# A change to a kernel

A Trainium2 kernel in raw Bass. Each change is traced through the code before it is run; then its result is given, and at the end why.

## The inputs

From the reference program:

~~~python
kernel_name = 'mk_gnn_preln_d4_gnn_r32_cd4fd2'
~~~

The reference program's inputs, by name, type and shape:

~~~text
x: float32 [3125, 64]
src: int32 [53125]
dst: int32 [53125]
edge_attr_64: float32 [53125, 64]
edge_weight: float32 [53125]
L1_gnn_W: float32 [64, 64]
L1_gnn_b: float32 [64]
L2_gnn_W_self: float32 [64, 64]
L2_gnn_W_neigh: float32 [64, 64]
L3_gnn_msg_W1: float32 [192, 128]
L3_gnn_msg_b1: float32 [128]
L3_gnn_msg_W2: float32 [128, 64]
L3_gnn_msg_b2: float32 [64]
L3_gnn_node_W1: float32 [128, 128]
L3_gnn_node_b1: float32 [128]
L3_gnn_node_W2: float32 [128, 64]
L3_gnn_node_b2: float32 [64]
L3_gnn_ln_scale: float32 [64]
L3_gnn_ln_offset: float32 [64]
~~~

## The kernel

This version passes the check below. Parts that the changes do not touch are left out, as marked.

~~~python
from contextlib import ExitStack
import concourse.bass as bass
from concourse import mybir
F32 = mybir.dt.float32
F16 = mybir.dt.float16
BF16 = mybir.dt.bfloat16
I32 = mybir.dt.int32
ALU = mybir.AluOpType
ACT = mybir.ActivationFunctionType
AX = mybir.AxisListType
N = 3125
E = 53125
D = 64
HID = 128
P = 128
NC = -(-N // P)
# ... lines 17 to 21 left out
G = 4
Q = 4
# ... lines 24 to 28 left out
W = 128
# ... lines 30 to 33 left out
PW = 20
PC = NC * PW
PS = 8
ITB = PAIRS // PS
AW = N - 1 + PW
# ... lines 39 to 42 left out
TK = T + KC
LOW = 2048.0
NOWHERE = 4000
# ... lines 46 to 51 stand in the diff
PIECES = (slice(0, 7), slice(7, 13), slice(13, 19), slice(19, NC))
BANKS = tuple(slice(4 * k, min(4 * k + 4, NC)) for k in range(ROUNDS))
THR = SUBS * NC
FILLS = 10
IT1 = 12
NB = (T - IT1 * Q * G) // (2 * PS)
T1 = IT1 * Q * G
# ... lines 59 to 61 left out
SUMS1 = Q * IT1 + PS * NB
assert NB == IT1 + 2 and NB % 2 == 0
assert PAIRS == PS * ITB and AW % 2 == 0 and AW >= WIDE and THR >= NC
GP = 125
PASS_DEG, PASS_L0, PASS_L1, PASS_L2, PASS_L3 = 0, 1, 4, 5, 6
NPASS = 7
def general_path(nc, sem, base_row, x, src, dst, edge_attr, edge_weight, w1, b1, w2s, w2n, mw1, mb1, mw2, mb2,
                 nw1, nb1, nw2, nb2, ln_scale, ln_offset, out):
    with ExitStack() as ctx:
        def sb(name, shape, dt=F32):
            return ctx.enter_context(nc.sbuf_tensor(name, shape, dt))
# ... lines 73 to 87 left out
        iota_p = sb("general_iota_p", [P, 1])
# ... lines 89 to 109 left out
        hs = sb("general_hs", [GP, NC, D])
# ... lines 111 to 126 left out
        X = sb("general_X", [P, Q, G, 2 * D])
# ... lines 128 to 135 left out
        msg = sb("general_msg", [P, 2, G, D])
        big = ctx.enter_context(nc.psum_tensor("general_big", [P, 4, 512], F32))
        seg = ctx.enter_context(nc.psum_tensor("general_seg", [P, 4, 512], F32))
# ... lines 139 to 143 left out
        gathered = [sem(f"gathered{q}") for q in range(Q)]
# ... lines 145 to 157 left out
        acc_step = sem("acc_step")
# ... lines 159 to 162 left out
        rstd_in, rstd_out = sem("rstd_in"), sem("rstd_out")
        gathers_begun = sem("gathers_begun")
        tail_loaded = sem("tail_loaded")
        ev = sem
        def on_sync(sp):
# ... lines 168 to 187 left out
            sp.dma_start(pr_table[N:N + W, :], ident[:, :]).then_inc(ev("pr_stored"), 16)
# ... lines 189 to 192 left out
            sp.dma_start(pr_table[0:N, :].rearrange("(p c) h -> p c h", c=NC), pr_sb[:, :, :]).then_inc(ev("pr_stored"), 16)
            sp.wait_ge(ev("pr_stored"), 32)
            sp.wait_ge(drel_stored, 32)
            def l3_loads(it, q, base, edges):
                sp.wait_ge(seg_done[q], 1 + PASS_L3 * IT + it)
                if edges == G * P:
                    sp.dma_start(X[:, q, :, D:2 * D],
                                 edge_attr[bass.ds(base * P, G * P), :].rearrange("(j e) d -> e j d", e=P)).then_inc(edges_loaded[q], 16)
                else:
                    whole = edges // P
                    sp.dma_start(X[:, q, 0:whole, D:2 * D],
                                 edge_attr[base * P:(base + whole) * P, :].rearrange("(j e) d -> e j d", e=P)).then_inc(tail_loaded, 16)
                    sp.wait_ge(tail_loaded, 16)
                    sp.dma_start(X[0:edges - whole * P, q, whole, D:2 * D],
                                 edge_attr[(base + whole) * P:E, :]).then_inc(edges_loaded[q], 16)
                sp.dma_start(drel_bc[:, q, :], drel_flat[bass.ds(base * P, G * P)].partition_broadcast(P)).then_inc(drel_loaded[q], 16)
# ... lines 209 to 211 left out
                for j in range(G):
                    sp.dma_start(prw[:, q, j, :], pr_table[bass.ds(nodes[j], W), :]).then_inc(prw_loaded[q], 16)
# ... lines 214 to 221 left out
        def on_gpsimd(pool):
# ... lines 223 to 226 left out
            pool.iota(iota_i[:, :], [[1, P]], base=0, channel_multiplier=0).then_inc(pool_chain, 1)
            pool.iota(iota_ip[:, :], [[1, 1]], base=0, channel_multiplier=1).then_inc(pool_chain, 1)
            pool.wait_ge(pool_chain, 3)
            pool.affine_select(out=ident[:, :], in_=ident[:, :], compare_op=ALU.not_equal, fill=1.0,
                               base=0, pattern=[[-1, P]], channel_multiplier=1).then_inc(fills, 1)
            pool.tensor_copy(iota_row[:, :], iota_i[:, :]).then_inc(fills, 1)
            pool.tensor_copy(iota_p[:, :], iota_ip[:, :]).then_inc(fills, 1)
# ... lines 234 to 236 left out
            pool.memset(X[:, :, :, :], 0.0).then_inc(fills, 1)
            def powers(k):
                pool.wait_ge(rstd_in, k)
                pool.tensor_tensor(st_b[:, :], st_a[:, :], neg_half[0:GP, :], ALU.pow).then_inc(rstd_out, 1)
            def gathers(g):
                pool.wait_ge(table_stored, 16 * (g + 1))
                with pool.Fori(0, IT) as it:
                    for q in range(Q):
                        pool.wait_ge(idx_ready[q], g * IT + it + 1)
                        pool.wait_ge(seg_done[q], 1 + (g + 1) * IT + it)
                        pool.sem_inc(gathers_begun, 1)
                        for j in range(G):
                            pool.indirect_dma_start(
                                out=X[:, q, j, 0:D], out_offset=None, in_=table,
                                in_offset=bass.IndirectOffsetOnAxis(ap=idx[:, q, j:j + 1], axis=0)).then_inc(gathered[q], 16)
# ... lines 252 to 264 left out
        def evacuate_h(act, layer):
            for k in range(ROUNDS):
                chunks = min(4, NC - 4 * k)
                act.wait_ge(ev(f"h_ps_{layer}"), k + 1)
                nc.scalar.copy(h_t[:, 4 * k:4 * k + chunks, :],
                               seg[0:D, k % 4, 0:chunks * GP].rearrange("d (c p) -> d c p", p=GP)).then_inc(ev(f"h_t_{layer}"), 1)
        def on_scalar(act):
            for free in x_t_ready + hid_ready + msg_ready:
                act.sem_inc(free, 1)
            def copy_idx(n, g, it, q):
                act.wait_ge(seg_done[q], 1 + n)
                nc.scalar.copy(idx[:, q, :], src_i[:, bass.ds(it * (Q * G) + q * G, G)]).then_inc(idx_ready[q], 1)
            act.wait_ge(ev("edge_cols"), 3)
            act.wait_ge(fills, 7)
            with act.Fori(0, IT) as it:
                for q in range(Q):
                    act.wait_ge(seg_done[q], 1 + it)
                    nc.scalar.copy(ow[:, q, :, 1], wcol[:, bass.ds(it * (Q * G) + q * G, G)]).then_inc(ev(f"ow_ready{q}"), 1)
# ... lines 283 to 476 left out
        def on_vector(dve):
# ... lines 478 to 480 left out
            def link(op):
                links[0] += 1
                op.then_inc(dve_chain, 1)
                dve.wait_ge(dve_chain, links[0])
# ... lines 485 to 488 left out
            def invsqrt():
                pows[0] += 1
                dve.wait_ge(rstd_out, pows[0])
            def normalize(dst_, src_):
# ... lines 493 to 497 left out
                dve.tensor_scalar(st_a[:, :], st_c[:, :], 1.0 / D, EPS, ALU.mult, ALU.add).then_inc(rstd_in, 1)
# ... lines 499 to 505 left out
            def edge_pass(n, weighted=False, acc=acc_t, rows=D, l3=False):
                with dve.Fori(0, IT) as it:
                    for q in range(Q):
                        base = it * (Q * G) + q * G
# ... lines 510 to 518 left out
                        if l3:
                            dve.wait_ge(drel_loaded[q], (it + 1) * 16)
                            dve.tensor_scalar(onehot_t[:, q, :], drel_bc[:, q, :], iota_p[:, 0:1], None, ALU.is_equal).then_inc(onehot_t_ready[q], 1)
                    for q in range(Q):
                        base = it * (Q * G) + q * G
                        bank = q % 2 if l3 else q
# ... lines 525 to 528 left out
                        for j in range(G):
                            dve.wait_ge(acc_step, Q * G + n * T + base + j)
                            window = acc[:, bass.ds(nodes[j], W)]
                            dve.tensor_tensor(window, window, seg[0:rows, bank, j * W:(j + 1) * W], ALU.add).then_inc(acc_step, 1)
            dve.wait_ge(ld_edges, 9 * 16)
            dve.tensor_copy(src_t[:, :, :], raw_src[:, :, :]).then_inc(ev("src_t_ready"), 1)
            dve.tensor_tensor(drel_t[:, :, :], raw_dst[:, :, :], raw_dst[:, :, 0:1].broadcast_to([P, 4, P]), ALU.subtract).then_inc(ev("drel_t_ready"), 1)
# ... lines 536 to 552 left out
            dve.tensor_copy(st_a[:, :], rdeg[:, :]).then_inc(rstd_in, 1)
# ... lines 554 to 562 left out
            dve.tensor_scalar(st_a[:, :], st_c[:, :], 1.0, None, ALU.add).then_inc(rstd_in, 1)
# ... lines 564 to 567 left out
            for g in range(3):
                clear_acc()
                dve.sem_inc(table_ready, 1)
# ... lines 571 to 582 left out
            dve.sem_inc(table_ready, 1)
# ... lines 584 to 587 left out
            for k in range(ROUNDS):
                chunks = min(4, NC - 4 * k)
                dve.wait_ge(ev("conv1_ps"), k + 1)
                dve.tensor_copy(h_t[:, 4 * k:4 * k + chunks, :],
                                seg[0:D, k % 4, 0:chunks * GP].rearrange("d (c p) -> d c p", p=GP)).then_inc(ev("conv1_t"), 1)
# ... lines 593 to 599 left out
            dve.sem_inc(table_ready, 1)
            dve.sem_inc(ev("h_L2"), 1)
# ... lines 602 to 606 left out
            dve.wait_ge(ev("neigh_out"), 1)
# ... lines 608 to 613 left out
            dve.sem_inc(table_ready, 1)
            dve.sem_inc(ev("h_L3"), 1)
# ... lines 616 to 622 left out
            dve.tensor_tensor(xs[:, :, :], xs[:, :, :], hs[:, :, :], ALU.add).then_inc(ev("out_ready"), 1)
        return {'sync': on_sync, 'gpsimd': on_gpsimd, 'scalar': on_scalar, 'tensor': on_tensor, 'vector': on_vector}
def dense_path(nc, sem, base_row, pair_row, x, src, dst, edge_attr, edge_weight, w1, b1, w2s, w2n, mw1, mb1, mw2, mb2,
               nw1, nb1, nw2, nb2, ln_scale, ln_offset, out):
    with ExitStack() as ctx:
        def sb(name, shape, dt=F32):
            return ctx.enter_context(nc.sbuf_tensor(name, shape, dt))
# ... lines 630 to 636 left out
        def carve(phase, n):
            at = carved[phase]
            carved[phase] = at + n
            assert at + n <= NC * AW // 2
            return a_words[:, at:at + n]
# ... lines 642 to 655 left out
        iota_p = sb("iota_p", [P, 1])
# ... lines 657 to 659 left out
        iota_r = sb("iota_r", [P, PC], F16)
# ... lines 661 to 695 left out
        hs = h_nb[:, :, D:2 * D]
# ... lines 697 to 716 left out
        X = carve("l3", Q * G * 2 * D).rearrange("p (q j d) -> p q j d", q=Q, j=G)
        onehot3 = carve("l3", Q * G * GW).rearrange("p (q j w) -> p q j w", q=Q, j=G)
        onehot_t = carve("l3", Q * G * P // 2)[0:RP, :].bitcast(BF16).rearrange("p (q e) -> p q e", q=Q)
        drel_bc = carve("l3", Q * G * P)[0:RP, :].rearrange("p (q e) -> p q e", q=Q)
        prw = carve("l3", Q * HID // 2)[0:RP, :].bitcast(BF16).rearrange("p (q h) -> p q h", q=Q)
        x_t = carve("l3", 2 * G * P).rearrange("p (r e) -> p r e", r=2)
        hid_t = carve("l3", 2 * G * P).rearrange("p (r e) -> p r e", r=2)
# ... lines 724 to 729 stand in the diff
        ones_bf = carve("l3", P // 2).bitcast(BF16)
        mb1_sb = carve("l3", 1)
        mw2_sb = carve("l3", D)
        mb2_bc = carve("l3", G * D)
        mb2_rest = carve("l3", G * D)
        mb2_parts = carve("l3", 3 * G * D // 2).bitcast(BF16).rearrange("p (k d) -> p k d", k=3)
        mb2_sum = carve("l3", G * D // 2).bitcast(BF16)
        nw1_ah = carve("l3", HID)
        nb1_sb = carve("l3", 1)
# ... lines 739 to 746 left out
        def carve1(n):
            at = place[0]
# ... lines 749 to 760 left out
        seg = ctx.enter_context(nc.psum_tensor("seg", [P, 4, 512], F32))
# ... lines 762 to 771 left out
        gathered = [sem(f"gathered{q}") for q in range(Q)]
# ... lines 773 to 785 left out
        acc_step = sem("acc_step")
        dve_chain = sem("dve_chain")
        pool_chain = sem("pool_chain")
        table_ready, table_stored = sem("table_ready"), sem("table_stored")
        gathers_begun = sem("gathers_begun")
        tail_loaded = sem("tail_loaded")
# ... lines 792 to 797 stand in the diff
        def per_node(v):
            return v[:, :].rearrange("p (c a) -> p c a", a=1).broadcast_to([P, NC, D])
        def load_nodes(eng, row, at, n, top):
            _, v = nc.values_load_multi_w_load_instructions(
                row[0:1, bass.ds(at, n)], engines=[eng.engine], min_val=0, max_val=top,
                skip_runtime_bounds_check_because="node or tile numbers, bounded where they were made")
# ... lines 804 to 809 left out
        def load_edges(sp):
# ... lines 811 to 820 left out
            sp.dma_start(xs[0:LASTN, NC - 1, :], x[(NC - 1) * P:N, :]).then_inc(ld_x, 16)
# ... lines 822 to 844 left out
        def on_sync(sp):
# ... lines 846 to 861 left out
            for a, b in ((mw1_se[0:D, :], mw1[0:D, :]), (mw1_se[D:2 * D, :], mw1[2 * D:3 * D, :]),
# ... lines 863 to 865 left out
                         (nb2_bc, nb2.partition_broadcast(P)),
                         (scale_bc, ln_scale.partition_broadcast(P)), (offset_bc, ln_offset.partition_broadcast(P)),
                         *((mb2_bc[:, j * D:(j + 1) * D], mb2.partition_broadcast(P)) for j in range(G))):
                sp.dma_start(a, b).then_inc(ld_l3, 16)
            for k, cols in enumerate(HALVES):
                sp.wait_ge(table_ready, k + 3)
                sp.dma_start(table_nodes[:, cols, :], hs[:, cols, :]).then_inc(table_stored, 16)
            sp.wait_ge(ev("pr_ready"), 1)
            sp.dma_start(pr_table.rearrange("(c p) h -> p c h", p=P), pr_parts.rearrange("p c k h -> p c (k h)")).then_inc(ev("pr_stored"), 16)
# ... lines 875 to 880 stand in the diff
                                 edge_attr[bass.ds(base * P, G * P), :].rearrange("(j e) d -> e j d", e=P)).then_inc(edges_loaded[q], 16)
                else:
                    whole = edges // P
                    sp.dma_start(X[:, q, 0:whole, D:2 * D],
                                 edge_attr[base * P:(base + whole) * P, :].rearrange("(j e) d -> e j d", e=P)).then_inc(tail_loaded, 16)
                    sp.wait_ge(tail_loaded, 16)
                    sp.dma_start(X[0:edges - whole * P, q, whole, D:2 * D],
                                 edge_attr[(base + whole) * P:E, :]).then_inc(edges_loaded[q], 16)
                sp.dma_start(drel_bc[:, q, :], drel_flat[bass.ds(base * P, G * P)].partition_broadcast(RP)).then_inc(drel_loaded[q], 16)
                node = load_nodes(sp, base_row, base, 1, N - 1)[0]
                sp.dma_start(prw[:, q, :], pr_table[bass.ds(node, GW), :].rearrange("r (k h) -> (r k) h", k=3)).then_inc(prw_loaded[q], 16)
# ... lines 892 to 900 left out
            sp.dma_start(out[(NC - 1) * P:N, :], xs[0:LASTN, NC - 1, :]).then_inc(ev("out_stored"), 16)
            sp.wait_ge(ev("out_stored"), 48)
        def pad_edges(pool):
# ... lines 904 to 912 left out
            pool.affine_select(out=ident[:, :], in_=ident[:, :], compare_op=ALU.not_equal, fill=1.0,
                               base=0, pattern=[[-1, P]], channel_multiplier=1).then_inc(fills, 1)
# ... lines 915 to 921 left out
        def on_gpsimd(pool):
# ... lines 923 to 927 left out
            def gathers(g, rows, slot_free):
                pool.wait_ge(table_stored, 32 * (g + 1))
                with pool.Fori(0, (IT1, IT)[g]) as it:
                    for q in range(Q):
                        pool.wait_ge(idx_ready[q], g * IT1 + it + 1)
# ... lines 933 to 938 stand in the diff
            def rows_summed(it, q):
                pool.wait_ge(seg_done[q], 1 + it)
            def rows_transposed(it, q):
# ... lines 942 to 945 left out
            pool.tensor_tensor(drel_t.rearrange("p (c e) -> p c e", e=P), dst_t.rearrange("p (c e) -> p c e", e=P),
                               group_base_f.rearrange("p (c a) -> p c a", a=1).broadcast_to([P, 4, P]),
                               ALU.subtract).then_inc(ev("drel_t_ready"), 1)
# ... lines 949 to 951 left out
            pool.tensor_tensor(total, xs[:, :, :], per_node(st_c), ALU.subtract).then_inc(ev("centred0"), 1)
# ... lines 953 to 956 left out
            pool.memset(A[:, :, N - PW:AW], 0.0).then_inc(ev("edges_cleared"), 1)
# ... lines 958 to 963 left out
            pool.sem_inc(ev("w_parts_ready"), 1)
# ... lines 965 to 967 left out
            def chunk_distance(c):
                firsts = load_nodes(pool, first_row, c * SUBS, SUBS, T)
                pool.wait_ge(hot_d_ready, c)
                for u in range(SUBS):
                    pool.tensor_tensor(rel[:, u * KS:(u + 1) * KS], dst_c[:, bass.ds(firsts[u], KS)],
                                       chunk_start[:, bass.ds(c, 1)].broadcast_to([P, KS]), ALU.subtract).then_inc(ev("rel_ready"), 1)
                pool.wait_ge(hot_d_used, c)
                for u in range(SUBS):
                    pool.tensor_copy(w_near[:, u * KS:(u + 1) * KS, :], w_parts[:, bass.ds(firsts[u], KS), :]).then_inc(ev("w_near_ready"), 1)
# ... lines 977 to 981 left out
        def steps(eng, stages):
            longest = max(lag for lag, _ in stages)
            peeled = -(-longest // Q)
            def one_step(it, s, first, last):
                for lag, f in stages:
                    if first <= s - lag < last:
                        f(it + (s - lag) // Q, (s - lag) % Q)
            for s in range(peeled * Q):
                one_step(0, s, 0, GROUPS)
            with eng.Fori(peeled, IT) as it:
                for s in range(Q):
                    one_step(it, s, -longest, Q)
            for s in range(longest):
                one_step(IT, s, -longest, 0)
        def copy_idx(it, q):
            nc.scalar.copy(idx[:, q, :], src_i[:, bass.ds(it * (Q * G) + q * G, G)]).then_inc(idx_ready[q], 1)
        def on_scalar(act):
            for free in x_t_ready + hid_ready + msg_ready:
                act.sem_inc(free, 1)
            act.sem_inc(window_kept, 4)
# ... lines 1002 to 1014 left out
            def keep_windows(it, degrees):
                bases = load_nodes(act, pair_row, it * PS, PS, N - 1)
                for k in range(PS):
# ... lines 1018 to 1021 left out
                    if degrees and k == PS - 2:
                        act.wait_ge(hot_d_used, it)
                        nc.scalar.copy(deg[:, bass.ds(it - 1, 1), :], seg[:, 0:1, 0:4]).then_inc(ev("deg_kept"), 1)
# ... lines 1025 to 1029 left out
            def copy_sums(n):
                for k in range(ROUNDS):
# ... lines 1032 to 1035 left out
                    nc.scalar.copy(sums_t[:, k % 2, 0:cols], seg[:, 2 + k % 2, 0:cols]).then_inc(ev("sums_t"), 1)
# ... lines 1037 to 1041 left out
            for k in range(ROUNDS):
                n = min(4, NC - 4 * k) * P
                act.wait_ge(ev("conv1_ps"), k + 1)
                nc.scalar.copy(acc_t[:, 4 * k * P:4 * k * P + n], seg[0:D, k % 2, 0:n]).then_inc(ev("conv1_t"), 1)
# ... lines 1046 to 1070 left out
            for q in range(Q):
                act.wait_ge(seg_done[q], 1 + IT1)
                copy_idx(0, q)
            copy_sums(3)
            for k in range(ROUNDS):
# ... lines 1076 to 1079 left out
                nc.scalar.copy(turn2_ring[:, k % 2, 0:n], seg[:, k % 2, 0:n]).then_inc(ev("h_t_L2"), 1)
            for k in range(ROUNDS):
                n = min(4, NC - 4 * k) * P
                act.wait_ge(ev("h_ps_L3"), k + 1)
                nc.scalar.copy(h_t[:, 4 * k * P:4 * k * P + n], seg[D:2 * D, k % 4, 0:n]).then_inc(ev("h_t_L3"), 1)
            def pr_cols(k):
                return slice(4 * k, min(4 * k + 4, NC))
            for k in range(ROUNDS + 1):
                if k < ROUNDS:
                    act.wait_ge(ev("pr_ps"), k + 1)
                    nc.scalar.copy(pr_parts[:, pr_cols(k), 0, :], pr_round(k)).then_inc(ev("pr_high"), 1)
                if k:
                    act.wait_ge(ev("pr_copied"), k)
                    nc.scalar.copy(pr_parts[:, pr_cols(k - 1), 1, :], pr_rest[:, pr_cols(k - 1), :]).then_inc(ev("pr_middle"), 1)
# ... lines 1094 to 1109 left out
            def message(it, q):
                r, k = q % 2, it * 2 + q // 2
                act.wait_ge(msg_done[r], k + 2)
                if q >= 2:
                    act.wait_ge(seg_done[q - 2], 2 + IT1 + it)
                else:
                    act.wait_ge(seg_done[q + 2], 1 + IT1 + it)
                nc.scalar.activation(msg[:, r, :, :], seg[:, 2 + r, 0:G * D].rearrange("p (j d) -> p j d", d=D),
                                     ACT.Relu).then_inc(msg_ready[r], 1)
            steps(act, [(0, next_idx), (3, copy_rows), (4, hidden), (5, message)])
            for k in range(ROUNDS):
# ... lines 1121 to 1124 left out
                nc.scalar.activation(y1_t[:, k % 2, 0:n], seg[:, k % 4, 0:n], ACT.Relu, bias=nb1_sb).then_inc(ev("y1_ready"), 1)
        def on_tensor(pe):
            for free in seg_done + hid_done + msg_done:
# ... lines 1128 to 1133 stand in the diff
            pe.wait_ge(fills, FILLS)
            def turn_rows0(b, t, name):
                pe.wait_ge(ev(name + "_ready"), 1)
# ... lines 1137 to 1237 left out
            def apply_block(b, buf, q):
                if q == 0:
                    pe.wait_ge(window_kept, (b + ITB) * PS + (PS + 4))
                    if not (isinstance(b, int) and b == 0):
                        pe.wait_ge(acc_step, b * 12 - 11)
# ... lines 1243 to 1247 left out
            def group_sums(it, q):
                pe.wait_ge(gathered[q], (it + 1) * (16 * G))
                pe.wait_ge(onehot_ready[q], it + 1)
                pe.wait_ge(acc_step, it * 12 + (1 + (2, 3, 8, 13)[q]))
# ... lines 1252 to 1268 left out
            pe.wait_ge(acc_step, Q + SUMS1)
# ... lines 1270 to 1300 left out
                for c in range(4 * k, min(4 * k + 4, NC)):
                    op = nc.tensor.matmul(big[:, k % 4, (c % 4) * HID:(c % 4 + 1) * HID], h_t[:, c * P:(c + 1) * P], mw1_r, start=True, stop=True)
                op.then_inc(ev("pr_ps"), 1)
# ... lines 1304 to 1312 stand in the diff
                    op = nc.tensor.transpose(big[:, r, j * P:(j + 1) * P], X[:, q, j, :], ident[:, :])
                op.then_inc(transposed[r], 1)
            def hidden_sums(it, q):
# ... lines 1316 to 1322 left out
            def message_sums(it, q):
# ... lines 1324 to 1326 left out
                nc.tensor.matmul(seg[:, 2 + r, 0:G * D], ones_bf[:, :], mb2_sum, start=True, stop=True)
                for j in range(G):
                    op = nc.tensor.matmul(seg[:, 2 + r, j * D:(j + 1) * D], hid_t[:, r, j * P:(j + 1) * P],
                                          mw2_sb, start=False, stop=True, skip_group_check=True)
                op.then_inc(msg_done[r], 1)
            def window_sums(it, q):
                r, k = q % 2, it * 2 + q // 2
                pe.wait_ge(msg_ready[r], k + 2)
# ... lines 1335 to 1344 stand in the diff
                    n = min(4, NC - 4 * k) * P
                    cols = slice(4 * k * P, 4 * k * P + n)
                    if k >= 4:
                        pe.wait_ge(ev("y1_ready"), k - 3)
                    nc.tensor.matmul(seg[:, k % 4, 0:n], nw1_ah, acc_mem[:, cols], start=True, stop=True).then_inc(ev("y1_ps"), 1)
                if k >= 1:
                    pe.wait_ge(ev("y1_ready"), k)
                    for c in range(4 * k - 4, min(4 * k, NC)):
                        op = nc.tensor.matmul(big_nodes[:, c, :], y1_t[:, (k - 1) % 2, (c % 4) * P:(c % 4 + 1) * P], nw2_sb,
                                              start=True, stop=True)
# ... lines 1355 to 1360 stand in the diff
                op.then_inc(dve_chain, 1)
                dve.wait_ge(dve_chain, links[0])
            def per_feature(v):
                return v.rearrange("p (a d) -> p a d", a=1).broadcast_to([P, NC, D])
            def invsqrt(root=st_b[:, :], square=st_a[:, :], step=st_d[:, :]):
                guess = root.bitcast(I32)
                link(dve.tensor_scalar(guess, square.bitcast(I32), 1, None, ALU.logical_shift_right))
                link(dve.tensor_scalar(guess, guess, -1.0, float(0x5f3759df), ALU.mult, ALU.add))
# ... lines 1369 to 1380 left out
            def split3(value, parts, rest):
# ... lines 1382 to 1384 left out
                link(dve.tensor_tensor(rest, rest, parts(1), ALU.subtract))
                link(dve.tensor_copy(parts(2), rest))
            def one_hots(n, onehot, weighted, it, q):
                dve.wait_ge(seg_done[q], it + (1 + n * IT1))
                for j in range(G):
                    t = it * (Q * G) + (q * G + j)
                    if weighted:
                        op = dve.tensor_scalar(onehot[:, q, j, :], iota_r[:, 0:GW], drel[:, bass.ds(t, 1)], wcol[:, bass.ds(t, 1)],
                                               ALU.is_equal, ALU.mult)
# ... lines 1394 to 1405 stand in the diff
                dve.wait_ge(window_built, it * PS + (5 + 4 * h))
                same_as(lanes1, key_l[:, tiles], P, 8).then_inc(ev("lanes_plain"), 1)
                dve.wait_ge(ev("lanes_plain"), b * 2 + (h + 1))
                for m, part in enumerate((mantissa_hi, mantissa_lo)):
                    op = dve.tensor_tensor(hot_l1[:, h, m, :, :], lanes1,
                                           part[:, tiles].rearrange("p (a k) -> p a k", a=1).broadcast_to([P, P, 8]), ALU.mult)
# ... lines 1412 to 1421 left out
            def add_pairs(b, buf, half, steps_done):
                nodes = load_nodes(dve, pair_row, b * PS + (T1 // 2 + 4 * half), 4, N - 1)
                dve.wait_ge(ev("applied"), b + 1)
                for i in range(4):
                    k = 4 * half + i
                    dve.wait_ge(acc_step, steps_done + i)
                    window = acc_t[:, bass.ds(nodes[i], PW)]
                    dve.tensor_tensor(window, window, seg[0:D, 2 + buf, k * PW:(k + 1) * PW], ALU.add).then_inc(acc_step, 1)
            def block_step(b, buf, hots, rows, sums, added):
                for q in range(Q):
# ... lines 1432 to 1434 left out
                        weighted_hots(b, q)
                    if rows:
                        one_hots(0, onehot1, True, b - 2, q)
# ... lines 1438 to 1446 stand in the diff
                dve.tensor_scalar(onehot_t[:, q, :], drel_bc[:, q, :], row_of[0:RP, 0:1], None, ALU.is_equal).then_inc(onehot_t_ready[q], 1)
            dve.wait_ge(ld_edges, 13 * 16)
            dve.wait_ge(bases_loaded, 8 * 16)
# ... lines 1450 to 1452 left out
            def per_tile(v):
                return v.rearrange("p (c a) -> p c a", a=1).broadcast_to([P, 4, P])
            dve.tensor_scalar(src_lo, raw_src, P - 1, None, ALU.bitwise_and).then_inc(ev("src_lo_ready"), 1)
            link(dve.tensor_scalar(src_hi, raw_src, 7, None, ALU.logical_shift_right))
            link(dve.scalar_tensor_tensor(key_rest, src_hi, float(PW), raw_dst, ALU.mult, ALU.add))
            dve.tensor_tensor(rows_of(key_r_t), rows_of(key_rest), per_tile(pair_base), ALU.subtract).then_inc(ev("key_r_t_ready"), 1)
            dve.wait_ge(ev("key_r_t_ready"), 1)
            link(dve.tensor_tensor(rows_of(key_rest), rows_of(raw_dst), per_tile(next_base), ALU.not_equal))
            dve.scalar_tensor_tensor(key_b_t, key_rest, float(NO_KEY), src_hi, ALU.mult, ALU.add).then_inc(ev("key_b_t_ready"), 1)
# ... lines 1462 to 1474 left out
            dve.sem_inc(ev("keys_ready"), 1)
            dve.wait_ge(ev("counts_ps"), 1)
            link(dve.tensor_scalar(first_row[:, :], banks[7][0:1, P:P + THR], 1.0, 0.0, ALU.subtract, ALU.max))
            dve.sem_inc(ev("ranges_ready"), 1)
# ... lines 1479 to 1481 left out
            def window_hots(it, degrees):
                for h in range(2):
                    dve.wait_ge(window_built, it * PS + (5 + 4 * h))
                    same_as(hot_l[:, h, :, :], key_l[:, bass.ds(it * (2 * PS) + 8 * h, 8)], P, 8)
                    same_as(hot_b[:, h, :, :], key_b[:, bass.ds(it * PS + 4 * h, 4)], NC, 4).then_inc(lanes_ready, 1)
                    for k in range(4 * h, 4 * h + 4):
# ... lines 1488 to 1492 left out
                        if degrees and k == 2:
                            dve.wait_ge(ev("rel_ready"), it * SUBS)
                            dve.wait_ge(hot_d_used, it - 1)
                            dve.tensor_tensor(hot_d, rel.rearrange("p (a k) -> p a k", a=1).broadcast_to([P, SUB, KD]),
                                              iota_d.rearrange("p v u k -> p v (u k)"), ALU.is_equal).then_inc(hot_d_ready, 1)
# ... lines 1498 to 1500 left out
            dve.sem_inc(ev("variances0"), 1)
# ... lines 1502 to 1520 left out
            for cols in PIECES:
                link(dve.scalar_tensor_tensor(cur[:, cols, :], total[:, cols, :], 0.0, per_node(st_b)[:, cols, :], ALU.max, ALU.mult))
                split_features(0, cur[:, cols, :], hop[:, cols, :], cols)
                dve.sem_inc(ev("parts_ready"), 1)
# ... lines 1525 to 1537 left out
            for n in range(3):
                for k in range(ROUNDS):
# ... lines 1540 to 1542 left out
                    sums = round_nodes(n, k)[rows, 0:wide, :]
# ... lines 1544 to 1546 left out
                    if n < 2:
                        parts = x_parts[(n + 1) % 2]
                        link(dve.tensor_tensor(cur[rows, cols, :], sums, per_node(dinv0sq)[rows, cols, :], ALU.mult))
                        dve.sem_inc(ev("sums_read"), 1)
# ... lines 1551 to 1553 left out
                        dve.sem_inc(ev("parts_ready"), 1)
                    else:
                        dve.sem_inc(ev("sums_read"), 1)
# ... lines 1557 to 1564 left out
            dve.sem_inc(ev("conv1_in"), 1)
# ... lines 1566 to 1594 left out
            for cols in PIECES:
                link(dve.scalar_tensor_tensor(hs[:, cols, :], hs[:, cols, :], 0.0, per_node(st_b)[:, cols, :], ALU.max, ALU.mult))
                split_features(0, hs[:, cols, :], cur[:, cols, :], cols)
                dve.sem_inc(ev("parts_ready"), 1)
            link(dve.memset(nb[:, NC - 1, :], 0.0))
            for k in range(ROUNDS):
# ... lines 1601 to 1605 left out
                dve.sem_inc(ev("sums_read"), 1)
            dve.sem_inc(ev("nb_ready"), 1)
            dve.sem_inc(ev("adjacency_over"), 1)
            link(dve.memset(X[:, Q - 1, :, :], 0.0))
            for m, cols in enumerate(bank_cols):
                dve.wait_ge(ev("turn2_used"), min(2 * m + 2, ROUNDS))
                link(dve.tensor_tensor(xs[:, cols, :], xs[:, cols, :], big_nodes[:, cols, :], ALU.add))
                centre(hs, xs[:, :, :], cur[:, :, :], cols)
            invsqrt()
            for cols in HALVES:
                dve.scalar_tensor_tensor(hs[:, cols, :], hs[:, cols, :], 0.0, per_node(st_b)[:, cols, :],
                                         ALU.max, ALU.mult).then_inc(table_ready, 1)
# ... lines 1618 to 1623 stand in the diff
                    dve.wait_ge(ev("pr_high"), k + 1)
                    dve.tensor_tensor(pr_rest[:, cols, :], pr_round(k), pr_parts[:, cols, 0, :], ALU.subtract).then_inc(ev("pr_copied"), 1)
                if k:
                    cols = slice(4 * k - 4, min(4 * k, NC))
                    dve.wait_ge(ev("pr_middle"), k)
                    link(dve.tensor_tensor(pr_parts[:, cols, 2, :], pr_rest[:, cols, :], pr_parts[:, cols, 1, :], ALU.subtract))
            dve.sem_inc(ev("pr_ready"), 1)
            dve.wait_ge(ld_l3, 15 * 16)
            split3(mb2_bc, lambda k: mb2_parts[:, k, :], mb2_rest)
            link(dve.memset(mb2_sum, 0.0))
            link(dve.memset(ones_bf, 1.0))
# ... lines 1635 to 1641 stand in the diff
                dve.wait_ge(ev("y1_used"), min(2 * m + 2, ROUNDS))
                link(dve.tensor_tensor(nb[:, cols, :], big_nodes[:, cols, :], per_feature(nb2_bc)[:, cols, :], ALU.add))
                centre(cur[:, :, :], nb, scratch, cols)
                link(dve.tensor_tensor(cur[:, cols, :], cur[:, cols, :], per_feature(scale_bc)[:, cols, :], ALU.mult))
            invsqrt()
            for cols in HALVES:
# ... lines 1648 to 1654 stand in the diff
        sems = {}
        def sem(name):
            if name not in sems:
                sems[name] = ctx.enter_context(nc.semaphore(name))
            return sems[name]
        base_row = ctx.enter_context(nc.sbuf_tensor("base_row", [1, T + G], I32))
        pair_row = ctx.enter_context(nc.sbuf_tensor("pair_row", [1, PAIRS], I32))
        crowded = ctx.enter_context(nc.sbuf_tensor("crowded", [1, 1], I32))
# ... lines 1663 to 1666 left out
        general = general_path(nc, lambda name: sem(SHARED.get(name, name)), base_row[:, :], *args)
# ... lines 1668 to 1710 left out
        def _(dve):
            dve.memset(base_row[:, T:T + G], N - 1).then_inc(base_steps, 1)
            dve.memset(same[:, :, :], 0.0).then_inc(base_steps, 1)
            dve.wait_ge(base_loaded, 32)
            dve.tensor_scalar(tile_block[:, :], base_row[:, 0:T], 5, None, ALU.logical_shift_right).then_inc(base_steps, 1)
            dve.wait_ge(base_steps, 3)
            dve.tensor_copy(pair_row[:, :], base_row[:, 0:T:2]).then_inc(base_steps, 1)
            dve.tensor_tensor(same[:, 0, 0:PAIRS], base_row[:, 2:T + 2:2], base_row[:, 0:T:2], ALU.subtract).then_inc(base_steps, 1)
            dve.tensor_copy(same[:, 0, PAIRS:PAIRS + 1], base_row[:, 0:1]).then_inc(base_steps, 1)
            dve.tensor_tensor(same[:, 1, 0:PAIRS - 1], base_row[:, 1:T - 1:2], base_row[:, 2:T:2], ALU.is_equal).then_inc(base_steps, 1)
            dve.tensor_tensor(same[:, 2, 0:T - KS + 1], tile_block[:, 0:T - KS + 1], tile_block[:, KS - 1:T], ALU.is_equal).then_inc(base_steps, 1)
            dve.tensor_tensor(same[:, 3, :], base_row[:, G:T + G], base_row[:, 0:T], ALU.subtract).then_inc(base_steps, 1)
            dve.wait_ge(base_steps, 9)
            dve.tensor_scalar(same[:, 0, :], same[:, 0, :], PW - 0.5, None, ALU.is_gt).then_inc(base_steps, 1)
            dve.tensor_scalar(same[:, 3, :], same[:, 3, :], GW - 0.5, None, ALU.is_gt).then_inc(base_steps, 1)
            dve.wait_ge(base_steps, 11)
            dve.tensor_reduce(crowded[:, :], same[:, :, :].rearrange("a k t -> a (k t)"), AX.X, ALU.max).then_inc(crowded_ready, 1)
# ... lines 1728 to 1747 left out
    for i, (shape, dtype) in enumerate(_OUTS):
# ... lines 1749 to 1754 left out
~~~

## The check

Each version is built for the chip and then run in the instruction-level simulator with its race detector on. The run must end, and the outputs must be finite and agree with the reference within bounds. A version can fail by a data race, a semaphore race, a deadlock, NaN or inf, wrong values, a read of memory that it has not written, or a refusal by the build. The simulator fills memory that was never written with NaN and refuses most reads of bytes that still belong to an earlier tile.

## Change 1, to the kernel above

~~~diff
--- before.py
+++ after.py
@@ -46,6 +46,10 @@
 NO_KEY = 512
 GW = 42
 RP = 3 * GW
+SPAN = 4 * P
+HIGH = -(-N // SPAN)
+MADE = (1, 3)
+SCALE = 1024.0
 GROUPS = T // G
 EARLY = 3 * 4 * P + 12
 HALVES = (slice(0, 12), slice(12, NC))
@@ -724,6 +728,14 @@
         msg = carve("l3", 2 * G * D).rearrange("p (r j d) -> p r j d", r=2, j=G)
         pr_parts = carve("l3", NC * 3 * HID // 2).bitcast(BF16).rearrange("p (c k h) -> p c k h", k=3, h=HID)
         pr_rest = carve("l3", NC * HID).rearrange("p (c h) -> p c h", h=HID)
+        h_parts = carve("l3", NC * D).bitcast(F16).rearrange("p (k c f) -> p k c f", k=2, f=D)
+        keys = carve("l3", 2 * P).bitcast(I32).rearrange("p (u e) -> p u e", u=2)
+        keys_low = carve("l3", 2 * P).bitcast(I32).rearrange("p (u e) -> p u e", u=2)
+        keys_high = carve("l3", 2 * P).bitcast(I32).rearrange("p (u e) -> p u e", u=2)
+        hot_low = carve("l3", 4 * P).bitcast(F16).rearrange("p (u m e) -> p u m e", u=2, m=4)
+        hot_high = carve("l3", P).bitcast(F16)[0:HIGH, :].rearrange("p (u e) -> p u e", u=2)
+        others = carve("l3", HIGH * D // 2).bitcast(F16)[0:HIGH, :]
+        iota_4 = carve("l3", 4)
         y1_t = carve("l3", 2 * 4 * P).rearrange("p (r e) -> p r e", r=2)
         mw1_se = carve("l3", HID)
         mw1_r = carve("l3", HID)[D:2 * D, :]
@@ -792,6 +804,9 @@
         ev = sem
         def round_nodes(n, k):
             return big[:, (n * ROUNDS + k) % 4, 0:4 * D].rearrange("p (c d) -> p c d", d=D)
+        made = seg[:, 1, 0:HIGH * D]
+        keys_loaded = [sem(f"keys_loaded{u}") for u in range(2)]
+        senders_ready, rows_made, rows_chosen = sem("senders_ready"), sem("rows_made"), sem("rows_chosen")
         def pr_round(k):
             chunks = min(4, NC - 4 * k)
             return big[:, k % 4, 0:chunks * HID].rearrange("p (c h) -> p c h", h=HID)
@@ -875,6 +890,11 @@
             sp.wait_ge(ev("pr_stored"), 16)
             sp.wait_ge(drel_stored, 32)
             def l3_loads(it, q, base, edges):
+                if q in MADE:
+                    u = q // 2
+                    sp.wait_ge(senders_ready, it * 2 + (u + 1))
+                    tile = src[bass.ds(base * P + 2 * P, P)]
+                    sp.dma_start(keys[:, u, :], tile.partition_broadcast(P)).then_inc(keys_loaded[u], 16)
                 sp.wait_ge(hid_done[q % 2], 1 + 2 * it + q // 2)
                 if edges == G * P:
                     sp.dma_start(X[:, q, :, D:2 * D],
@@ -933,6 +953,8 @@
                         slot_free(it, q)
                         pool.sem_inc(gathers_begun, 1)
                         for j in range(G):
+                            if g == 1 and q in MADE and j == 2:
+                                continue
                             pool.indirect_dma_start(
                                 out=rows[:, q, j, 0:D], out_offset=None, in_=table,
                                 in_offset=bass.IndirectOffsetOnAxis(ap=idx[:, q, j:j + 1], axis=0)).then_inc(gathered[q], 16)
@@ -1128,6 +1150,7 @@
                 pe.sem_inc(free, 1)
             for free in hid_done:
                 pe.sem_inc(free, 1)
+            pe.sem_inc(rows_made, 2)
             pe.sem_inc(window_built, PS)
             for free in transposed:
                 pe.sem_inc(free, 2)
@@ -1304,9 +1327,26 @@
             pe.wait_ge(ev("pr_copied"), ROUNDS)
             pe.wait_ge(ld_l3, 15 * 16)
             pe.wait_ge(ev("mb2_ready"), 1)
+            def make_rows(it, q):
+                if q not in MADE:
+                    return
+                u = q // 2
+                pe.wait_ge(senders_ready, it * 2 + (u + 3))
+                pe.wait_ge(rows_chosen, it * 2 + (u + 1))
+                nc.tensor.matmul(made, hot_high[:, u, :], others, start=True, stop=False)
+                for m in (1, 2, 3, 0):
+                    held = h_parts[:, :, m::4, :]
+                    for k in range(2):
+                        op = nc.tensor.matmul(made[:, 0:held.shape[2] * D], hot_low[:, u, m, :], held[:, k, :, :],
+                                              start=False, stop=(m == 0 and k == 1))
+                op.then_inc(rows_made, 1)
             def turn_rows(it, q):
                 r, k = q % 2, it * 2 + q // 2
-                pe.wait_ge(gathered[q], (it + (IT1 + 1)) * (16 * G))
+                if q in MADE:
+                    pe.wait_ge(gathered[q], it * (16 * G - 16) + (16 * G * IT1 + 16 * G - 16))
+                    pe.wait_ge(rows_chosen, it * 2 + (q // 2 + 2))
+                else:
+                    pe.wait_ge(gathered[q], (it + (IT1 + 1)) * (16 * G))
                 pe.wait_ge(edges_loaded[q], (it + 1) * 16)
                 pe.wait_ge(x_t_ready[r], k + 1)
                 for j in range(G):
@@ -1335,10 +1375,11 @@
                 pe.wait_ge(onehot_ready[q], it + (IT1 + 1))
                 pe.wait_ge(acc_step, it * Q + (Q + SUMS1 + q - 1))
                 for j in range(G):
-                    op = nc.tensor.matmul(seg[0:D, r, 0:GW], msg[:, r, j, :], onehot3[:, q, j, :],
+                    op = nc.tensor.matmul(seg[0:D, 0, r * D:r * D + GW], msg[:, r, j, :], onehot3[:, q, j, :],
                                           start=(j == 0), stop=(j == G - 1))
                 op.then_inc(seg_done[q], 1)
-            steps(pe, [(0, turn_rows), (1, hidden_sums), (2, message_sums), (3, window_sums)])
+            pe.wait_ge(ev("h_parts_ready"), 1)
+            steps(pe, [(0, make_rows), (1, turn_rows), (2, hidden_sums), (3, message_sums), (4, window_sums)])
             pe.wait_ge(acc_step, Q + SUMS1 + GROUPS)
             for k in range(ROUNDS + 1):
                 if k < ROUNDS:
@@ -1355,6 +1396,8 @@
                     op.then_inc(ev("y1_used"), 1)
         def on_vector(dve):
             dve.sem_inc(acc_step, Q)
+            dve.sem_inc(senders_ready, 2)
+            dve.sem_inc(rows_chosen, 1)
             links = [0]
             def link(op):
                 links[0] += 1
@@ -1394,12 +1437,12 @@
                     else:
                         op = dve.tensor_scalar(onehot[:, q, j, :], iota_r[:, 0:GW], drel[:, bass.ds(t, 1)], None, ALU.is_equal)
                 op.then_inc(onehot_ready[q], 1)
-            def add_window(n, bank, it, q, steps_done):
+            def add_window(n, sums, it, q, steps_done):
                 node = load_nodes(dve, base_row, it * (Q * G) + q * G, 1, N - 1)[0]
                 dve.wait_ge(seg_done[q], it + (2 + n * IT1))
                 dve.wait_ge(acc_step, steps_done)
                 window = acc_t[:, bass.ds(node, GW)]
-                dve.tensor_tensor(window, window, seg[0:D, bank, 0:GW], ALU.add).then_inc(acc_step, 1)
+                dve.tensor_tensor(window, window, sums, ALU.add).then_inc(acc_step, 1)
             def weighted_lanes(b, h):
                 it = b + ITB
                 tiles = bass.ds(b * (2 * PS) + (T1 + 8 * h), 8)
@@ -1438,9 +1481,28 @@
                     at = b * 12 - 23 + (0, 1, 2, 7)[q]
                     if sums(q):
                         group = (b - 2, q - 3) if q == 3 else (b - 3, q + 1)
-                        add_window(0, group[1] % 2, group[0], group[1], at)
+                        add_window(0, seg[0:D, group[1] % 2, 0:GW], group[0], group[1], at)
                     if added and q >= 2:
                         add_pairs(b - 2, buf, q - 2, at + (1 if hots or q == 2 else 0))
+            def senders(it, q):
+                if q % 2:
+                    return
+                u = q // 2
+                dve.wait_ge(keys_loaded[u], (it + 1) * 16)
+                dve.tensor_scalar(keys_low[:, u, :], keys[:, u, :], SPAN - 1, None, ALU.bitwise_and).then_inc(ev("keys_split"), 1)
+                dve.tensor_scalar(keys_high[0:HIGH, u, :], keys[0:HIGH, u, :], 9, None, ALU.logical_shift_right).then_inc(ev("keys_split"), 1)
+                dve.wait_ge(ev("keys_split"), it * 4 + (2 * u + 2))
+                dve.wait_ge(rows_made, it * 2 + (u + 1))
+                for m in range(4):
+                    dve.tensor_scalar(hot_low[:, u, m, :], keys_low[:, u, :], iota_4[:, m:m + 1], 1.0 / SCALE, ALU.is_equal, ALU.mult)
+                dve.tensor_scalar(hot_high[:, u, :], keys_high[0:HIGH, u, :], iota_p[0:HIGH, 0:1], None, ALU.is_equal).then_inc(senders_ready, 1)
+            def choose_rows(it, q):
+                if q not in MADE:
+                    return
+                u = q // 2
+                dve.wait_ge(rows_made, it * 2 + (u + 3))
+                dve.wait_ge(transposed[q % 2], 1 + 2 * it + q // 2)
+                dve.tensor_reduce(X[:, q, 2, 0:D], made.rearrange("p (s f) -> p f s", f=D), AX.X, ALU.max).then_inc(rows_chosen, 1)
             def receivers(it, q):
                 dve.wait_ge(hid_done[q % 2], 1 + 2 * it + q // 2)
                 dve.wait_ge(drel_loaded[q], (it + 1) * 16)
@@ -1618,6 +1680,14 @@
             dve.wait_ge(table_ready, 4)
             dve.sem_inc(ev("h_L3"), 1)
             link(dve.memset(acc_t, 0.0))
+            link(dve.tensor_scalar(h_parts[:, 0, :, :], hs, SCALE, None, ALU.mult))
+            link(dve.scalar_tensor_tensor(h_parts[:, 1, :, :], hs, SCALE, h_parts[:, 0, :, :], ALU.mult, ALU.subtract))
+            for m in range(4):
+                link(dve.tensor_scalar(iota_4[:, m:m + 1], iota_p[:, :], float(m * P), None, ALU.add))
+            link(dve.tensor_scalar(others.rearrange("p (s f) -> p s f", f=D),
+                                   iota_r[0:HIGH, 0:HIGH].rearrange("p (s a) -> p s a", a=1).broadcast_to([HIGH, HIGH, D]),
+                                   iota_p[0:HIGH, 0:1], -16.0, ALU.not_equal, ALU.mult))
+            dve.sem_inc(ev("h_parts_ready"), 1)
             for k in range(ROUNDS + 1):
                 if k < ROUNDS:
                     cols = slice(4 * k, min(4 * k + 4, NC))
@@ -1635,7 +1705,7 @@
             for k in range(3):
                 link(dve.tensor_copy(mb2_sum[32 * k:32 * k + 1, :], mb2_parts[32 * k:32 * k + 1, k, :]))
             dve.sem_inc(ev("mb2_ready"), 1)
-            steps(dve, [(0, receivers), (0, lambda it, q: one_hots(1, onehot3, False, it, q)), (4, lambda it, q: add_window(1, q % 2, it, q, it * Q + (Q + SUMS1 + q)))])
+            steps(dve, [(0, senders), (0, receivers), (0, lambda it, q: one_hots(1, onehot3, False, it, q)), (2, choose_rows), (5, lambda it, q: add_window(1, seg[0:D, 0, (q % 2) * D:(q % 2) * D + GW], it, q, it * Q + (Q + SUMS1 + q)))])
             link(dve.tensor_tensor(xs[:, :, :], xs[:, :, :], hs, ALU.add))
             link(dve.tensor_tensor(xs[:, :, :], xs[:, :, :], per_feature(offset_bc), ALU.add))
             for m, cols in enumerate(bank_cols):
@@ -1648,7 +1718,9 @@
                 link(dve.tensor_tensor(cur[:, cols, :], cur[:, cols, :], per_node(st_b)[:, cols, :], ALU.mult))
                 dve.tensor_tensor(xs[:, cols, :], xs[:, cols, :], cur[:, cols, :], ALU.add).then_inc(ev("out_ready"), 1)
         return {'load_edges': load_edges, 'load_bases': load_bases, 'pad_edges': pad_edges, 'early_done': early_done, 'sync': on_sync, 'gpsimd': on_gpsimd, 'scalar': on_scalar, 'tensor': on_tensor, 'vector': on_vector}
-SHARED = {"ow_ready0": "pr_high", "ow_ready1": "pr_middle"}
+SHARED = {"ow_ready0": "pr_high", "ow_ready1": "pr_middle", "ow_ready2": "keys_loaded0", "ow_ready3": "keys_loaded1",
+          "rstd_in": "senders_ready", "rstd_out": "rows_made", "self_out": "rows_chosen", "self_kept": "keys_split",
+          "neigh_out": "h_parts_ready"}
 def build(nc, *args):
     dst = args[2]
     with ExitStack() as ctx:
~~~

### Trace

**1. Hunks.**
- Constants: SPAN=512, HIGH=ceil(3125/512)=7, MADE=(1,3), SCALE=1024.
- New l3 carves: h_parts, keys, keys_low, keys_high, hot_low, hot_high, others, iota_4.
- `made` is seg bank 1, columns 0:448. New semaphores: keys_loaded0/1, senders_ready, rows_made, rows_chosen, keys_split, h_parts_ready.
- Sync loads 128 sender keys per made group. Pool skips gather j==2 there.
- PE seeds rows_made 2, adds make_rows, changes the turn_rows waits, and moves both windows into seg bank 0 at columns r*64. Its lags become 0..4.
- DVE seeds senders_ready 2 and rows_chosen 1, adds senders and choose_rows, generalises add_window, builds h_parts, iota_4 and others, and uses lags 0, 2 and 5.
- SHARED renames general-path semaphores.

**2. Space and shapes.** New words: 1600+768+512+128+224+4=3236. The l3 limit is 25*3144/2=39300. The printed large carves include X 2048, onehot3 672, onehot_t 1024, drel_bc 2048, prw 256, x_t, hid_t, y1_t 1024 each, msg 512, pr_parts 4800, pr_rest 3200, so growth is small against the limit. h_parts has 3200 F16 for 2*25*64, hot_low 1024 for 2*4*128, hot_high 256, others 448. All match.

**3. Arithmetic of made.** Node n = 512s+128m+p sits at chunk c=4s+m. `h_parts[:, :, m::4, :]` has 7 chunks for m=0 and 6 for the others, so it writes 448 or 384 columns. The last node 3124 = 6*512+52 has m=0, which covers s=6. `others` gives -16 for every s that differs from the key's high part. hs is a ReLU of a 64-wide normalised row, hence 0 to about 8. Wrong slots are below zero and the max takes the right one. 8*1024 fits fp16, 1/1024 is exact in fp16, and two parts hold about 22 bits. Values agree. Rows past LASTN in the last chunk can enter only slot s=6, where `others` gives -16 for any key that selects them; their filler is in left-out lines, though the existing code already takes hs through all-partition operations.

**4. Accumulation bits.** The Trainium skill's PSUM page says `first_mm` clears the whole bank for the written quadrants. In bank 1 only the `others` matmul starts, and it covers 448 columns. The order 1,2,3,0 puts stop on a full-width matmul. In bank 0 each window is four consecutive PE matmuls, so no other group is open when the next start clears bits. The data of the previous window stay.

**5. Operands.** Matmul operands are both F16 in SBUF, K=7 or 128, starting at partition 0. PSUM is read by one DVE input. The bitwise_and and shift work on I32, as src_lo and src_hi already do. The tile keys are below 4096, exact in fp32. Legal.

**6. keys.** First trip: l3_loads waits for senders_ready 1 or 2, which the seed 2 meets. At it=1,u=0 it waits for 3, which is senders(0,u0), after the reads of keys. senders waits for keys_loaded (it+1)*16, one DMA in flight per semaphore. keys_split gets 2 per call: it=0 gives 2 and 4, it=1 gives 6 and 8, matching it*4+2u+2. Last trip: base 412, slice 52992..53120 is inside 53125. The tail group has three whole tiles, so tile 2 is full.

**7. rows_made and rows_chosen.** After make(it,u), rows_made is 2it+u+3. choose waits for exactly that. senders waits for 2it+u+1, the make of the previous trip in the same slot, so hot_low is free. After choose(it,u), rows_chosen is 2it+u+2. turn_rows waits for that, and make waits for 2it+u+1, the preceding choose. Bank 1 is therefore ordered by write, read and write.

**8. X slot.** choose_rows writes X[:,q,2,0:64]. transposed starts at 2, and the turn of (it-1,q) makes it 2it+q//2+1. The wait is `1 + 2 * it + q // 2`, equal. Other gathers write j=0,1,3, and the edge DMA writes columns 64:128. Disjoint.

**9. gathered.** Phase 0 leaves 64*IT1. Phase 1 adds 48 a trip for q=1,3. The wait at it=0 is 64*IT1+48, and at it=1 it is 96 above the base. Correct. next_idx stands in left-out lines. If it waited for gathered at 64 per trip it would stall, but that line cannot be read.

**10. Deadlock.** Take odd g. make(g) needs senders(g-1) at DVE step g-1. choose(g) is at DVE step g+2 and PE turn(g) at PE step g+1. DVE steps g+1 and g+2 need hidden(g-3) and hidden(g-2), at PE steps g-1 and g. The keys that DVE step g+1 needs come after sync's wait for hidden(g-3), PE step g-1, whose turn(g-2) needs choose(g-2) at DVE step g. Every edge goes back. With lag 5, steps peels 2 trips, loops 2..25 and drains 5 steps.

**11. Bank 0.** Can PE write window g while DVE reads window g-1 from the same bank and quadrants? `pe.wait_ge(acc_step, it * Q + (Q + SUMS1 + q - 1))` covers only adds through g-2. For even g, turn_rows(g+3) comes first in the PE step and waits for choose(g+3) at DVE step g+5, after add(g-1) at step g+4. Closed, as long as there is a group g+3. For odd g, the PE step opens with make_rows(g+4), which waits for choose(g+2). That stands immediately before add(g-1) in DVE step g+4. No printed wait covers that one add.

**12. How real is it?** Bytes are disjoint: columns 0:42 against 64:106. After choose(g+2) DVE does only a node load and one 42-column add, whose seg_done was issued in PE's earlier step. PE must run nine fp16 matmuls of 384 or 448 columns, four transposes, the hidden and message matmuls, and only then the window. At about 190 ns each the nine alone take over 1.6 us. Overlap in time is very unlikely, though nothing states the order. A detector that demands order per bank would report it.

**13. Other places.** seg banks 0 and 1 were last read by scalar copies before the pr matmuls. The y1 loop waits for all adds. h_parts is written by DVE after adjacency_over and ordered to PE by h_parts_ready. The SHARED names serve exclusive paths.

**14. Weighing.** The riskiest access is the odd window write in bank 0 beside add(g-1). Disjoint columns keep the bytes apart, and the wait for choose(g+2), followed by the long PE run, likely keeps the two apart in time. A pass is narrowly more likely, with a bank conflict as the main alternative.

Verdict before the run: it passes the check (chance of passing: 56 in 100).

### Result

The version deadlocked.

~~~text
DeadlockException: Deadlock detected!
simulate(): machine quiescent with 9 timeline(s) still parked — deadlock:
  Core 0: PE waits for DVE, DVE waits for PE.
  The program has branches, so an instruction said to be still to come may never run.
  Core 0: PE is stuck at I-5518 (RegisterAlu, just before kernel.py:1353): rows_chosen (Sem178) is 2 and must be >= 3. DVE I-11148 (TensorReduce, kernel.py:1505) would add 1, but comes 11 instructions after I-11134, where DVE is stuck; 4 more instructions would add to it.
  Core 0: DVE is stuck at I-11134 (TensorScalarPtr, kernel.py:1438): seg_done0 (Sem121) is 13 and must be >= 14. PE I-5554 (Matmult, kernel.py:1378) would add 1, but comes 21 instructions after I-5518, where PE is stuck; 1 more instruction would add to it.
  Core 0: SP is stuck at I-11698 (FusedRegOps, just before kernel.py:900): hid_done0 (Sem145) is 3 and must be >= 4. PE I-5532 (Matmult, kernel.py:1362) would add 1, but comes 9 instructions after I-5518, where PE is stuck; 2 more instructions would add to it.
  Core 0: ACT is stuck at I-2611 (EventSemaphore, just before kernel.py:1126): transposed1 (Sem142) is 3 and must be >= 4. PE I-5526 (Matmult, kernel.py:1353) would add 1, but comes 5 instructions after I-5518, where PE is stuck; 2 more instructions would add to it.
  Core 0: PL is
~~~

## Trying a fix

PE waits for `rows_chosen` 3 in `turn_rows(0, 3)`, which `choose_rows(0, 3)` at DVE step 5 supplies. DVE is held earlier, at step 4: `one_hots` for it=1, q=0 needs `seg_done0` 14, from `window_sums(0, 0)`, which lag 4 puts at PE step 4 behind that turn. SP and ACT wait for later PE work; the PL line is cut. Lag 4 for windows beside `(0, ... one_hots)` set it off. At g=5 the make of group 5 and `choose_rows` of group 3 form the same loop. Building one-hots of g must follow the choice of g-1: lag 1, listed after `choose_rows`, supplies it. Reordering alone leaves the first loop. Step 11's unordered bank 0 add, otherwise next to be exposed, is closed by counting add g-1.

~~~diff
--- before.py
+++ after.py
@@ -1374,5 +1374,5 @@
                 pe.wait_ge(msg_ready[r], k + 2)
                 pe.wait_ge(onehot_ready[q], it + (IT1 + 1))
-                pe.wait_ge(acc_step, it * Q + (Q + SUMS1 + q - 1))
+                pe.wait_ge(acc_step, it * Q + (Q + SUMS1 + q))
                 for j in range(G):
                     op = nc.tensor.matmul(seg[0:D, 0, r * D:r * D + GW], msg[:, r, j, :], onehot3[:, q, j, :],
@@ -1706,5 +1706,5 @@
                 link(dve.tensor_copy(mb2_sum[32 * k:32 * k + 1, :], mb2_parts[32 * k:32 * k + 1, k, :]))
             dve.sem_inc(ev("mb2_ready"), 1)
-            steps(dve, [(0, senders), (0, receivers), (0, lambda it, q: one_hots(1, onehot3, False, it, q)), (2, choose_rows), (5, lambda it, q: add_window(1, seg[0:D, 0, (q % 2) * D:(q % 2) * D + GW], it, q, it * Q + (Q + SUMS1 + q)))])
+            steps(dve, [(0, senders), (0, receivers), (2, choose_rows), (1, lambda it, q: one_hots(1, onehot3, False, it, q)), (5, lambda it, q: add_window(1, seg[0:D, 0, (q % 2) * D:(q % 2) * D + GW], it, q, it * Q + (Q + SUMS1 + q)))])
             link(dve.tensor_tensor(xs[:, :, :], xs[:, :, :], hs, ALU.add))
             link(dve.tensor_tensor(xs[:, :, :], xs[:, :, :], per_feature(offset_bc), ALU.add))
~~~

DVE step s now needs PE windows only through step s-1, and PE step p needs DVE only through `choose_rows` in step p+1, ahead of its one-hots. The stricter `acc_step` wait for window g needs the add of g-1 at DVE step g+4, whose inputs come from PE step g+3 or earlier; at g=0 it equals `Q + SUMS1`, already reached. Space is unchanged. Left-out `next_idx` waits and an untested numerical path remain the main risks. Chance of passing: 77 in 100.

The patched version passed the check.

The run confirms that both loops are gone; the patched version was not run on a chip. The patch cures the fault and keeps the whole change. For odd groups it gives up the overlap of a window's matmuls with the previous add; for even groups but the last that order already held. The new lag and order were not run without the `acc_step` edit, so that the bank 0 add was "otherwise next to be exposed" stays unproven.

## Why change 1 failed

The rule comes from the code: each engine meets its waits in program order, so two waits on two engines close a cycle when the increment that each needs stands behind the other. Before the change `turn_rows` waited for no row choice made by DVE, so the slot-reuse wait in `one_hots` could not hold up the turn ahead of its window. The printed waits form a real cycle, so a chip would hang too (not run).

The trace in hindsight. Step 10 went wrong. It listed DVE steps g+1 and g+2 as needing only hidden sums, and keys that wait on hidden sums, and ended "Every edge goes back". It never counted `dve.wait_ge(seg_done[q], it + (1 + n * IT1))` in `one_hots`, which at DVE step g+1 needs `window_sums` of group g-3, at PE step g+1.

Step 11 had half of it: for even g it placed the window behind `turn_rows` of g+3 and so behind DVE step g+5. It used this as protection and did not ask what DVE step g+4 needed first.

Step 11's other concern, the odd window beside the previous add in bank 0, is a separate gap in the printed waits, which the deadlock left untested. Disjoint columns, on which step 14 leaned, are no protection on a chip: by the Trainium skill's PSUM page, two engines in one bank and quadrant at once collide even there. The patched version orders that add before the window. Step 14's forecast of a pass fell with step 10.

To carry over. When a new cross-engine stage enters a software-pipelined schedule and lags shift, tabulate every wait of every stage, old ones included, against the step and the position within it of its increment; here an unchanged slot-reuse wait in `one_hots` closed the cycle.
